# A change to a kernel

A Trainium2 kernel in raw Bass. Each change is traced through the code before it is run; then its result is given, and at the end why.

## The inputs

From the reference program:

~~~python
kernel_name = 'mk_macaron_d1_jaxref_r8_83ef56'
~~~

The reference program's inputs, by name, type and shape:

~~~text
L0_attn_x: float32 [8, 512, 128]
L0_attn_wq: float32 [128, 128]
L0_attn_bq: float32 [128]
L0_attn_wk: float32 [128, 128]
L0_attn_bk: float32 [128]
L0_attn_wv: float32 [128, 128]
L0_attn_bv: float32 [128]
L0_attn_wo: float32 [128, 128]
L0_attn_bo: float32 [128]
L0_attn_gamma: float32 [128]
L0_attn_beta: float32 [128]
L0_ffn_router_w: float32 [64, 128]
L0_ffn_w_gate: float32 [64, 128, 96]
L0_ffn_w_up: float32 [64, 128, 96]
L0_ffn_w_down: float32 [64, 96, 128]
L0_ffn_ws_gate_up: float32 [128, 192]
L0_ffn_ws_down: float32 [96, 128]
~~~

## The kernel

This version passes the check below. Parts that the changes do not touch are left out, as marked.

~~~python
from contextlib import ExitStack
import concourse.bass as bass
from concourse import mybir
F32 = mybir.dt.float32
BF16 = mybir.dt.bfloat16
U32 = mybir.dt.uint32
I32 = mybir.dt.int32
ALU = mybir.AluOpType
ACT = mybir.ActivationFunctionType
X = mybir.AxisListType.X
P = 128
def macaron_kernel(nc, x_in, wq, bq, wk, bk, wv, bv, wo, bo, gamma, beta,
                   router_w, w_gate, w_up, w_down, ws_gate_up, ws_down, out):
    B, S, D = x_in.shape
    T = B * S
    NT = T // P
    E, _, F = w_gate.shape
    K8, C = 8, 64
    NP2 = E // 2
    GT = 4
    NG = NT // GT
    NQ = E // 4
    XW = D + E
    H, HD = 16, 8
    HS = S // H
    NH = P // HS
    NPART = 3
    LR = NPART * (NPART + 1) // 2 * HD
    CR = P // 2
    ER = CR + LR
    MR = ER + HD
    BT = 4
    NB = T // BT
    HC = C // 2
    EG = P // HC
    NK = E // EG
    SCALE = float(HD) ** -0.5
    MINUS_ONES = -(1.0 + 0x3F80 * 2.0 ** -23 + 2.0 ** -8)
    LN_EPS = 1e-5
    NBUF = 4
    NPB = 8
    HEAD = 6
    AW = 19072
    assert NH * HS == P and C * 2 == P and T % (P * GT) == 0
    x_rows = x_in.rearrange("b s d -> (b s) d")
    out_rows = out.rearrange("b s d -> (b s) d")
    xw_dram = [nc.dram_tensor(f"dispatch_rows{p}", [T, XW], F32, kind="Internal").ap() for p in range(2)]
    parts_dram = nc.dram_tensor("qk_parts", [4, NH, 2 * NPART, P, HS], BF16, kind="Internal").ap()
    ctx_dram = nc.dram_tensor("ctx", [4, P, 512], F32, kind="Internal").ap()
    acc_dram = [nc.dram_tensor(f"sums{p}", [2 * T + 2 * P, D], F32, kind="Internal").ap() for p in range(2)]
    list_dram = [nc.dram_tensor(f"lists{p}", [2, E, HC], F32, kind="Internal").ap() for p in range(2)]
    with ExitStack() as ctx:
        def sb(name, shape, dt=F32):
            return ctx.enter_context(nc.sbuf_tensor(name, shape, dt))
        def sem(name):
            return ctx.enter_context(nc.semaphore(name))
        def wait(eng, s, value):
            if isinstance(s, Event):
                s, value = s.sem, value + s.base
            if isinstance(value, int) and value <= 0:
                return
            eng.wait_ge(s, value)
        def wait_each(eng, *waits):
            ready, taken = [], []
            for s, value in waits:
                if isinstance(s, Event):
                    s, value = s.sem, value + s.base
                if not isinstance(value, int):
                    count = eng.alloc_register()
                    eng.reg_mov(count, value)
                    taken.append(count)
                    value = count
                elif value <= 0:
                    continue
                ready.append((s, value))
            for s, value in ready:
                eng.wait_ge(s, value)
            for count in taken:
                eng.free_register(count)
        def wait_apart(eng, *waits):
            wait_each(eng, (s_cst, 1), *waits)
        x_sb = sb("x_sb", [P, NT, D])
        z_sb = sb("z_sb", [P, NT * D])
        xT_all = z_sb[:]
        wgu_sb = sb("wgu_sb", [P, E, 2 * F])
        wd_sb = sb("wd_sb", [F, E, D])
        wsgu_sb = sb("wsgu_sb", [P, 2 * F])
        wsd_sb = sb("wsd_sb", [F, D])
        rw_sb = sb("rw_sb", [E, D])
        rwT = sb("rwT", [P, E])
        ident = sb("ident", [P, P])
        identb = sb("identb", [P, P], BF16)
        weight_of = sb("weight_of", [P, P // BT], BF16)
        block_base = sb("block_base", [P, NB // 2])
        spare = sb("spare", [P, 2])
        count = [sb(f"count{i}", [P, 2]) for i in range(2)]
        first_of = sb("first_of", [P, 3 * P])
        group_of = sb("group_of", [P, 2, EG])
        picked = [sb(f"picked{i}", [P, 2, EG]) for i in range(2)]
        pick_r = [sb(f"pick{i}", [P, 2]) for i in range(2)]
        row_f = [sb(f"row_f{i}", [P, 4]) for i in range(2)]
        sidx = sb("sidx", [P, NP2], U32)
        sums_sb = sb("sums_sb", [P, 4 * D])
        sum_r = [sums_sb[:, i * 2 * D:(i + 1) * 2 * D] for i in range(2)]
        stats = sb("stats", [P, NT, 6])
        mv = sb("mv", [P, NT, 2])
        rstd = sb("rstd", [P, NT])
        power = sb("power", [P, NT])
        xn_sb = sb("xn_sb", [P, 2, GT, D])
        arena = sb("arena", [P, AW])
        used = [0]
        def carve(words, start=None):
            if start is not None:
                used[0] = start
            a = used[0]
            used[0] += words
            assert used[0] <= AW, used[0]
            return arena[:, a:a + words]
        d_r = [carve(GT * E) for _ in range(2)]
        e_r = [carve(GT * E) for _ in range(2)]
        top_r = [carve(GT * K8) for _ in range(2)]
        w_r = [carve(GT * E) for _ in range(2)]
        m_r = [carve(GT) for _ in range(2)]
        den_r = [carve(GT) for _ in range(2)]
        xT_r = [carve(GT * P) for _ in range(2)]
        gT = [carve(2 * P) for _ in range(2)]
        hT = [carve(2 * P) for _ in range(2)]
        sil = [carve(2 * F) for _ in range(2)]
        assert used[0] <= 2 * H * P
        lists = carve(2 * NT * E, 2 * H * P)
        key = lists[:, 0:NT * E // 2].bitcast(BF16)
        KT = lists[:, NT * E:NT * E + NB // 2]
        small = lists[0:E, NT * E + NB // 2:NT * E + NB // 2 + (3 + BT) * C]
        candidates = lists[0:E, NT * E + NB // 2 + (3 + BT) * C:NT * E + NB // 2 + (3 + 2 * BT) * C]
        block_top = small[:, 0:C]
        block_bits, block_key = [small[:, i * C:(i + 1) * C].bitcast(I32) for i in (1, 2)]
        block_bit = [small[:, (3 + b) * C:(4 + b) * C].bitcast(I32) for b in range(BT)]
        cand = carve(C)
        merged = carve(2 * C)
        slots = carve(C)
        kc = carve(NP2)
        tok_row = carve(NP2)
        gidx = carve(NP2).bitcast(U32)
        NGB = 16
        gat_at = used[0]
        gat_all = carve(NGB * XW)
        gat = [gat_all[:, k * XW:(k + 1) * XW] for k in range(NGB)]
        hid = [carve(2 * F) for _ in range(2)]
        y_r = [carve(2 * D) for _ in range(2)]
        same = [carve(3 * P) for _ in range(3)]
        shh = [carve(GT * P) for _ in range(2)]
        shu = [carve(GT * P) for _ in range(2)]
        QC = H * P
        q_st = [carve(QC // 2, 0 if i == 0 else None).bitcast(BF16) for i in range(NBUF)]
        k_st = [carve(QC // 2).bitcast(BF16) for i in range(NBUF)]
        p_r = [carve(H * HS) for _ in range(NPB)]
        v_all = carve(NBUF * NH * 4 * 32)
        v_r = [v_all[:, i * NH * 128:(i + 1) * NH * 128].rearrange("p (g k c) -> p g k c", g=NH, k=4) for i in range(NBUF)]
        list_row = lists
        shs = [xT_r[0], xT_r[1]]
        xn_r = [carve(P) for _ in range(2)]
        xTt_r = [carve(P) for _ in range(2)]
        qk_r = [carve(2 * P) for _ in range(2)]
        res_r = [carve(2 * P) for _ in range(2)]
        part_r = [carve(3 * P).bitcast(BF16) for _ in range(2)]
        ctx_r = [carve(H * HS) for _ in range(2)]
        num_r = [carve(P) for _ in range(2)]
        den2_r = [carve(P) for _ in range(2)]
        cT_r = [carve(P) for _ in range(2)]
        mx_r = [carve(NH * 4) for _ in range(2)]
        mhl_r = [carve(NH * 4).bitcast(BF16) for _ in range(2)]
        mT_r = [carve(P // 2).bitcast(BF16)[0:32, :] for _ in range(2)]
        PAIRS = ((0, 3, 0), (0, 2, 3 * HD), (0, 1, 5 * HD), (1, 3, 6 * HD), (2, 3, ER))
        def heads(stack, rows, g):
            return stack[rows, g * 512:(g + 1) * 512]
        wqk_raw = sb("wqk_raw", [P, 2 * D])
        wqk_sb = sb("wqk_sb", [P, 2 * D])
        wv_sb = sb("wv_sb", [P, D])
        wo_sb = sb("wo_sb", [P, D])
        bqk_sb = sb("bqk_sb", [P, 2])
        bv_sb = sb("bv_sb", [P, 32])
        bo_sb = sb("bo_sb", [P, D])
        gamma_sb = sb("gamma_sb", [P, D])
        beta_sb = sb("beta_sb", [P, D])
        statz = sb("statz", [P, NT, 6])
        mvz = sb("mvz", [P, NT, 2])
        rstdz = sb("rstdz", [P, NT])
        negm = sb("negm", [P, NT])
        psum = ctx.enter_context(nc.psum_tensor("psum", [P, 8 * 512], F32))
# ... lines 190 to 224 left out
            def __init__(self, name, p):
                self.sem, self.base = ffn_sems[name], p * totals[name]
# ... lines 227 to 300 left out
        def use(kind, t):
            if isinstance(t, int):
                return where[kind, t]
            return 5 * t + (where[kind, 10] - 50)
        def lap(n, r, ring, per):
            return n * (per // ring) + (per - r * (per // ring))
        block = ctx.enter_context(nc.Block())
        @block.sync
        def _(sp):
# ... lines 310 to 327 left out
            def expert_weights(c):
                w, t = ((w_gate, wgu_sb[:, :, 0:F]), (w_up, wgu_sb[:, :, F:2 * F]), (w_down, wd_sb))[c // 8]
                part = slice(c % 8 * E // 8, (c % 8 + 1) * E // 8)
                sp.dma_start(t[:, part, :], w.rearrange("e k n -> k e n")[:, part, :]).then_inc(s_wexp, 16)
            def store_weights(f, g, r):
                ts = f.tiles[g]
                wait(sp, f.w, g + 1)
                sp.dma_start(xw_dram[f.p].rearrange("(i p) c -> p i c", p=P)[:, ts.start:ts.stop, D:XW],
                             w_r[r].rearrange("p (i e) -> p i e", i=GT)[:, 0:len(ts), :]).then_inc(f.ws[r].sem, 16)
            def ffn(f):
                def store_w(g, r):
                    store_weights(f, g, r)
# ... lines 340 to 348 left out
                def store_base(g, r):
                    wait(sp, f.shx if g < NG - 3 else f.shl, g + 1 if g < NG - 3 else g - (NG - 3) + 1)
                    sp.dma_start(acc_dram[f.p][T:2 * T, :].rearrange("(i p) d -> p i d", p=P)[:, bass.ds(g * GT, GT), :],
                                 x_sb[:, bass.ds(g * GT, GT), :]).then_inc(f.base[r].sem, 16)
                def store_list(h):
                    wait(sp, f.lst, h + 1)
                    sp.dma_start(list_dram[f.p][h], slots[0:E, h * HC:(h + 1) * HC]).then_inc(f.lsd.sem, 16)
                def load_rows(c):
                    part = slice(c * 4 * P, (c + 1) * 4 * P)
                    sp.dma_start(list_row[:, part], list_dram[f.p].rearrange("(o h) e c -> o (h e c)", o=1)[:, part].to_broadcast([P, 4 * P]))\
                      .then_inc(f.lrow[c].sem, 16)
# ... lines 360 to 386 left out
            def attention():
                def max_rows(t, r):
                    sp.wait_ge(a_read, use("m", t) + 1)
                    sp.dma_start(q_st[r][MR:MR + 2, :], mT_r[r % 2]).then_inc(a_mrow[r], 16)
                def stack_store(t, r):
                    sp.wait_ge(a_parts, t + 1)
                    sp.dma_start(parts_dram[r].rearrange("g c p s -> p (g c) s"),
                                 part_r[r % 2].rearrange("p (c s) -> p c s", s=HS)).then_inc(a_pst, 16)
# ... lines 395 to 413 left out
                def stack_load(t, r):
                    wait_each(sp, (a_ST, 16 * (t - 3)), (a_pst, 16 * t + 16))
                    queries_load(t, r)
                    if isinstance(t, int) and t == 0:
                        return
                    keys_load(t, r)
                def ctx_store(t, r):
                    sp.wait_ge(a_cx, t + 1)
                    sp.dma_start(ctx_dram[r], ctx_r[r % 2]).then_inc(a_cst, 16)
                def ctx_load(t, r):
                    wait_each(sp, (a_use, use("o", t - 2) + 1 if not isinstance(t, int) or t >= 2 else 0),
                              (a_cst, 16 * t + 16))
                    for k, dst in enumerate((num_r, den2_r)):
                        src = ctx_dram[r].rearrange("(g x) c -> g (x c)", g=NH)[:, k * HD * 512:(k + 1) * HD * 512]
                        sp.dma_start(dst[r % 2].rearrange("p (g s) -> p g s", g=NH),
                                     src.rearrange("g (p s) -> p g s", s=HS)).then_inc(a_cd[r % 2], 16)
                sp.wait_ge(s_vini, 1)
                sp.wait_ge(s_kini, 1)
                def first_rest():
                    parts = parts_dram[0].rearrange("g c (d j) s -> (c d) g (j s)", d=HD)
                    for first, last, row in PAIRS[3:]:
                        n, src = (last - first) * HD, NPART * HD
                        sp.dma_start(q_st[0][row:row + n, :], parts[first * HD:last * HD]).then_inc(a_late, 16)
                        sp.dma_start(k_st[0][row:row + n, :], parts[src:src + n]).then_inc(a_late, 16)
# ... lines 438 to 446 left out
                def step(n, r, end=NT):
                    mid = not isinstance(n, int)
                    if mid or n + 3 < end:
                        stack_load(n + 3, (r + 3) % NBUF)
                    if mid or n >= 1:
                        ctx_store(n - 1, (r - 1) % NBUF)
                        ctx_load(n - 1, (r - 1) % NBUF)
                    if mid or n + 1 < end:
                        max_rows(n + 1, (r + 1) % NBUF)
                    if mid or n + 4 < end:
                        stack_store(n + 4, r)
                def store_tokens(g):
# ... lines 459 to 489 left out
        def _(pool):
# ... lines 491 to 526 left out
            def token_rstd(f, g):
                ts = f.tiles[g]
                tiles = slice(ts.start, ts.stop)
                wait(pool, f.aggr, ts.stop)
                pool.tensor_scalar(rstd[:, tiles], mv[:, tiles, 1], LN_EPS, None, ALU.add).then_inc(f.ve.sem, 1)
                wait(pool, f.ve, g + 1)
                pool.tensor_tensor(rstd[:, tiles], rstd[:, tiles], power[:, 0:len(ts)], ALU.pow).then_inc(f.rs.sem, 1)
# ... lines 534 to 546 left out
                def shared_mul(g, r):
                    wait(pool, f.shs, g + 1)
                    wait(pool, f.shc, g + 1)
                    wait(pool, f.sho, g - 1)
                    pool.tensor_tensor(shh[r][0:F, :], shs[r][0:F, :], shu[r][0:F, :], ALU.mult).then_inc(f.shh.sem, 1)
                def shared_add(g):
                    wait(pool, f.shy, g + 1)
                    xs = x_sb[:, g * GT:(g + 1) * GT, :]
                    pool.tensor_tensor(xs, xs, z_sb[:, g * GT * P:(g + 1) * GT * P].rearrange("p (i d) -> p i d", i=GT),
                                       ALU.add).then_inc(f.shx.sem, 1)
# ... lines 557 to 568 left out
                def gather(k):
                    wait(pool, f.gtp, (k - NGB) // 2 + 1 if k >= NGB else 0)
                    wait(pool, f.pk, (k - NGB) // 2 + 1 if k >= NGB else 0)
                    wait(pool, f.idx, 1 + k // NK)
                    pool.indirect_dma_start(out=gat[k % NGB], out_offset=None, in_=xw_dram[f.p],
                                            in_offset=bass.IndirectOffsetOnAxis(ap=gidx[:, k:k + 1], axis=0),
                                            ).then_inc(f.gat[k % NGB].sem, 16)
# ... lines 576 to 615 left out
            def clear_stacks():
                wait(pool, ffns[0].smc, NQ)
                pool.memset(v_all, 1.0).then_inc(s_vini, 1)
                pool.wait_ge(s_vini, 1)
            def center(t, r):
                if t == GT:
                    root(GT, NT)
                normal(t, r)
                residual(t, r)
            def root(first, last):
                nth = {1: 1, GT: 2, NT: 3}[last]
                pool.wait_ge(a_aggr, last)
                pool.tensor_scalar(rstd[:, first:last], mv[:, first:last, 1], LN_EPS, None, ALU.add).then_inc(a_ve, 1)
                pool.wait_ge(a_ve, nth)
                pool.tensor_tensor(rstd[:, first:last], rstd[:, first:last], power[:, first:last], ALU.pow).then_inc(a_rs, 1)
                pool.wait_ge(a_rs, nth)
            def normal(t, r):
                xt = x_sb[:, bass.ds(t, 1), :].rearrange("p a d -> p (a d)")
                wait(pool, a_use, use("x", t - 2) + 1 if not isinstance(t, int) or t >= 2 else 0)
                wait(pool, a_zb, t - 1)
                pool.tensor_tensor(xn_r[r % 2], xt, mv[:, bass.ds(t, 1), 0].to_broadcast([P, D]), ALU.subtract)\
# ... lines 637 to 640 left out
            def residual(t, r):
                xt = x_sb[:, bass.ds(t, 1), :].rearrange("p a d -> p (a d)")
                pool.wait_ge(a_xn, t + 1)
                pool.tensor_tensor(z_sb[:, bass.ds(t * P, P)], xn_r[r % 2], bo_sb[:], ALU.add).then_inc(a_zb, 1)
                pool.tensor_tensor(xt, xt, beta_sb[:], ALU.add).then_inc(a_xb, 1)
            def split(t, r):
# ... lines 647 to 649 left out
                waits = [(a_read, use("q", t) + 1)]
                if not isinstance(t, int) or t >= 2:
                    waits.append((a_pst, 16 * (t - 1)))
                if t == 2:
# ... lines 654 to 662 left out
            def attention():
# ... lines 664 to 670 left out
                def z_gamma(g):
                    ts = ffns[1].tiles[g]
                    z = z_sb[:, ts.start * P:ts.stop * P].rearrange("p (i d) -> p i d", d=P)
                    pool.wait_ge(a_zn, ts.stop)
                    pool.tensor_tensor(z, z, gamma_sb[:].unsqueeze(1).to_broadcast([P, len(ts), P]), ALU.mult).then_inc(a_fin1, 1)
                def context(t, r):
                    pool.wait_ge(a_rc, t + 1)
                    wait(pool, a_use, use("o", t - 2) + 1 if not isinstance(t, int) or t >= 2 else 0)
                    pool.tensor_tensor(cT_r[r % 2], num_r[r % 2], den2_r[r % 2], ALU.mult).then_inc(a_ct, 1)
                split(2, 2)
# ... lines 681 to 720 left out
        def _(dve):
            def variance(first, last, stat, aggr):
                for i in range(first, last):
                    wait(dve, stat, i + 1)
                    dve.bn_aggr(mv[:, i, :], stats[:, i, :]).then_inc(aggr.sem if isinstance(aggr, Event) else aggr, 1)
            def token_stats(f, g):
                for i in range(g * GT, (g + 1) * GT):
                    dve.bn_stats(stats[:, i, :], x_sb[:, i, :]).then_inc(f.stat.sem, 1)
                variance(g * GT, (g + 1) * GT, f.stat, f.aggr)
            def v_copy(t, r):
                dve.wait_ge(a_use, use("v", t) + 1)
                wait(dve, a_PV, 4 * (t - 3))
                b = bv_sb[:].rearrange("p (k c) -> p k c", k=4).unsqueeze(1).to_broadcast([P, NH, 4, HD])
                dve.tensor_tensor(v_r[r][:, :, :, 0:HD], bank[7][:, 0:P].rearrange("p (g k c) -> p g k c", g=NH, k=4),
                                  b, ALU.add).then_inc(a_read, 1)
# ... lines 736 to 747 left out
            def neg_mean(f, g):
                tiles = slice(f.tiles[g].start, f.tiles[g].stop)
                wait(dve, f.rs, g + 1)
                dve.scalar_tensor_tensor(out=negm[:, tiles], in0=mv[:, tiles, 0], scalar=-1.0, in1=rstd[:, tiles],
                                         op0=ALU.mult, op1=ALU.mult).then_inc(f.nb.sem, 1)
            def neg_max(f, g, r):
                n = len(f.tiles[g])
                lg = bank[2 + r][:, 0:n * E].rearrange("p (j e) -> p j e", j=n)
                wait(dve, f.lg, g + 1)
                wait(dve, f.ex, g - 1)
                dve.tensor_reduce(m_r[r][:, 0:n], lg, X, ALU.max, negate=True).then_inc(f.mx.sem, 1)
# ... lines 759 to 778 left out
            def ffn(f):
# ... lines 780 to 802 left out
                def link(ins):
                    step[0] += 1
                    ins.then_inc(f.rnd.sem, 1)
                    wait(dve, f.rnd, step[0])
                def top_list(dst, src, done=None, last=False):
                    for c in range(0, HC, 8):
# ... lines 809 to 811 left out
                        else:
                            link(dve.max(dst[:, c:c + 8], src))
                        if not (last and final):
                            if done and final:
                                wait(dve, done, 1)
                            link(dve.match_replace(src, dst[:, c:c + 8], src, 0.0))
                def top_blocks(h):
                    part = slice(h * HC, (h + 1) * HC)
                    top_list(cand[:, part], KT, last=h == 1)
                def merge_blocks(h):
                    part, first = slice(h * HC, (h + 1) * HC), 2 * h * HC
                    link(dve.tensor_copy(merged[0:E, first:first + HC], cand[0:E, part]))
                    link(dve.tensor_copy(merged[0:E, first + HC:first + 2 * HC], cand[E:2 * E, part]))
                    top_list(block_top[:, part], merged[0:E, 0:first + 2 * HC], last=h == 1)
# ... lines 826 to 841 left out
                def top_tokens(h):
                    top_list(slots[0:E, h * HC:(h + 1) * HC], candidates[:, 0:(h + 1) * BT * HC], f.lst, last=h == 1)
# ... lines 844 to 850 left out
                def shared_add(g):
                    wait(dve, f.shy, g + 1)
                    xs = x_sb[:, g * GT:(g + 1) * GT, :]
                    dve.tensor_tensor(xs, xs, z_sb[:, g * GT * P:(g + 1) * GT * P].rearrange("p (i d) -> p i d", i=GT),
                                      ALU.add).then_inc(f.shl.sem, 1)
# ... lines 856 to 904 left out
                def sum_copy(q):
                    r = q % 2
                    wait(dve, f.sm, q + 1)
                    wait(dve, f.sca, 16 * 2 * (q - 1))
                    dve.tensor_copy(sum_r[r], bank[6][:, 0:2 * D]).then_inc(f.smc.sem, 1)
# ... lines 910 to 924 left out
                        sum_copy(q)
                    if q + 2 < NQ:
                        match(q + 2)
                    if q:
                        sum_copy(q)
                    if q + 2 < NQ:
                        pick(q + 2)
                    if q == 0:
                        open_blocks(1)
                    if q == 1:
                        top_tokens(1)
                    if q == 2:
                        indices(1)
                assert step[0] == totals["list_step"], step[0]
                def next_stats(g, now=False):
                    dve.wait_ge(s_xl[g], 16)
                    for j in range(GT):
                        dve.bn_stats(stats[:, bass.ds(g * GT + j, 1), :].rearrange("p a c -> p (a c)"),
                                     x_sb[:, bass.ds(g * GT + j, 1), :].rearrange("p a d -> p (a d)")).then_inc(a_stat, 1)
                        if now:
                            variance(j, j + 1, a_stat, a_aggr)
                if f.p == 1:
                    return
                for i in range(NBUF):
                    dve.memset(k_st[i][3 * P // 4:P, :].bitcast(F32), MINUS_ONES).then_inc(s_kset, 1)
                    dve.memset(q_st[i][CR:ER, QC // 2:QC], 0.0).then_inc(s_kset, 1)
                dve.wait_ge(s_kset, 2 * NBUF)
                for i in range(NBUF):
                    ins = dve.memset(k_st[i][CR:ER, 0:QC // 2], 0.0)
                ins.then_inc(s_kini, 1)
                dve.wait_ge(s_watt, 16 * 13)
                for i in range(2):
                    dve.tensor_copy(wqk_sb[:, i * D:(i + 1) * D].rearrange("k (d j) -> k d j", d=HD),
                                    wqk_raw[:, i * D:(i + 1) * D].rearrange("k (j d) -> k d j", d=HD)).then_inc(s_wqk, 1)
                next_stats(0, True)
                next_stats(1)
                next_stats(2)
                dve.wait_ge(s_vini, 1)
                split(0, 0)
                v_copy(0, 0)
                next_stats(3)
                next_stats(4)
                split(1, 1)
                v_copy(1, 1)
                for g in range(5, NG):
                    next_stats(g)
            def attention():
                variance(GT, NT, a_stat, a_aggr)
                def row_max(t, r, p):
                    dve.wait_ge(a_S, 8 * t + (p + 1))
                    src = psum[:, (p % 2) * 1024:(p % 2) * 1024 + 1024].rearrange("p (a k) -> p a k", a=2)
                    dve.tensor_reduce(mx_r[r % 2][:, p:p + 9:8], src, X, ALU.max).then_inc(a_mx, 1)
                def max_high(t, r):
                    dve.wait_ge(a_mx, 8 * t + 8)
                    dve.tensor_copy(mhl_r[r % 2][:, 0:4 * NH], mx_r[r % 2]).then_inc(a_hi, 1)
                def max_low(t, r):
                    dve.wait_ge(a_hi, t + 1)
                    dve.tensor_tensor(mhl_r[r % 2][:, 4 * NH:8 * NH], mx_r[r % 2], mhl_r[r % 2][:, 0:4 * NH],
                                      ALU.subtract).then_inc(a_hl, 1)
                def ctx_div(t, r):
                    dve.wait_ge(a_cd[r % 2], lap(t, r % 2, 2, 16 * 2))
                    dve.reciprocal(den2_r[r % 2], den2_r[r % 2]).then_inc(a_rc, 1)
                    if t < NT - 2:
                        return
                    dve.wait_ge(a_rc, t + 1)
                    wait(dve, a_use, use("o", t - 2) + 1)
                    dve.tensor_tensor(cT_r[r % 2], num_r[r % 2], den2_r[r % 2], ALU.mult).then_inc(a_ctl, 1)
                def z_add(t):
                    dve.wait_ge(a_use, use("o", t) + 1)
                    dve.wait_ge(a_zb, t + 1)
                    z = z_sb[:, bass.ds(t * P, P)]
                    dve.tensor_tensor(z, bank[7][:, 0:P], z, ALU.add).then_inc(a_read, 1)
                def z_stats(t):
                    dve.wait_ge(a_read, use("o", t) + 1)
                    dve.bn_stats(statz[:, bass.ds(t, 1), :].rearrange("p a c -> p (a c)"),
                                 z_sb[:, bass.ds(t * P, P)]).then_inc(a_zs, 1)
                for p in range(8):
                    row_max(0, 0, p)
                    if p == 3:
                        v_copy(2, 2)
                max_high(0, 0)
                max_low(0, 0)
                for p in range(HEAD):
                    row_max(1, 1, p)
                def z_var(g):
                    for t in ffns[1].tiles[g]:
                        dve.wait_ge(a_zs, t + 1)
                        dve.bn_aggr(mvz[:, t, :], statz[:, t, :]).then_inc(a_za, 1)
                def z_neg_mean(g):
                    ts = ffns[1].tiles[g]
                    tiles = slice(ts.start, ts.stop)
                    dve.wait_ge(a_zrs, g + 1)
                    dve.scalar_tensor_tensor(out=negm[:, tiles], in0=mvz[:, tiles, 0], scalar=-1.0, in1=rstdz[:, tiles],
                                             op0=ALU.mult, op1=ALU.mult).then_inc(a_znm, 1)
                def x_add(g):
                    ts = ffns[1].tiles[g]
                    z = z_sb[:, ts.start * P:ts.stop * P].rearrange("p (i d) -> p i d", d=P)
                    xs = x_sb[:, ts.start:ts.stop, :]
                    dve.wait_ge(a_xb, ts.stop)
                    dve.wait_ge(a_fin1, g + 1)
                    dve.tensor_tensor(xs, xs, z, ALU.add).then_inc(a_fin, 1)
                def x_stats(g, first=0, last=GT):
                    dve.wait_ge(a_fin, g + 1)
                    for i in ffns[1].tiles[g][first:last]:
                        dve.bn_stats(stats[:, i, :], x_sb[:, i, :]).then_inc(ffns[1].stat.sem, 1)
                def x_var(g):
                    ts = ffns[1].tiles[g]
                    variance(ts.start, ts.stop, ffns[1].stat, ffns[1].aggr)
                def xT_copy(g):
                    f = ffns[1]
                    wait(dve, f.xtp, g + 1)
                    wait(dve, f.xns[g % 2], 16 * (g // 2 + 1))
                    dve.tensor_copy(xT_all[:, g * GT * P:(g + 1) * GT * P], bank[g % 2][:]).then_inc(f.xts.sem, 1)
                def scored(g):
                    neg_max(ffns[1], g, g % 2)
                def routed(g):
                    top(ffns[1], g, g % 2)
                for n in range(NT):
                    r = n % NBUF
                    at = lambda k: (r + k) % NBUF
                    for p in range(8):
                        ahead, part = divmod(HEAD + p, 8)
                        if n + 1 + ahead < NT:
                            row_max(n + 1 + ahead, at(1 + ahead), part)
                            if part == 7:
                                max_high(n + 1 + ahead, at(1 + ahead))
                                max_low(n + 1 + ahead, at(1 + ahead))
                        if p == 0 and n >= 6 and n % GT == 2:
                            z_var((n - 6) // GT)
                        if p == 1 and n >= 8 and n % GT == 0:
                            neg_mean(ffns[1], (n - 8) // GT)
                        if p == 2 and n >= 2:
                            ctx_div(n - 2, at(-2))
                        if p == 3 and n >= 6 and n % GT == 2:
                            z_neg_mean((n - 6) // GT)
                        if p == 3 and n >= 7 and n % GT == 3:
                            x_add((n - 7) // GT)
                        if p == 3 and n + 3 < NT:
                            v_copy(n + 3, at(3))
                        if p in (5, 6) and n >= 7 and n % GT == 3:
                            x_stats((n - 7) // GT, 2 * (p - 5), 2 * (p - 4))
                        if p == 6 and n >= 2:
                            z_add(n - 2)
                        if p == 7 and n >= 7 and n % GT == 3:
                            x_var((n - 7) // GT)
                        if n == NT - 2 and p == 1:
                            xT_copy(0)
                        if n == NT - 2 and p == 7:
                            xT_copy(1)
                            scored(0)
                        if n == NT - 1 and p == 1:
                            xT_copy(2)
                            scored(1)
                            routed(0)
                        if n == NT - 1 and p == 4:
                            xT_copy(3)
                            scored(2)
                            ctx_div(NT - 2, (NT - 2) % NBUF)
                            routed(1)
                    if n >= 2:
                        z_stats(n - 2)
                z_add(NT - 2)
                z_stats(NT - 2)
                z_var(7)
                neg_mean(ffns[1], 6)
                routed(2)
                z_neg_mean(7)
                scored(3)
                routed(3)
                scored(4)
                ctx_div(NT - 1, (NT - 1) % NBUF)
                scored(5)
                x_add(7)
                x_stats(7)
                x_var(7)
                z_add(NT - 1)
                z_stats(NT - 1)
                z_var(8)
                neg_mean(ffns[1], 7)
                z_neg_mean(8)
                routed(4)
                x_add(8)
                x_stats(8)
                x_var(8)
                scored(6)
                routed(5)
                neg_mean(ffns[1], 8)
                scored(7)
                routed(6)
                routed(7)
                scored(8)
                routed(8)
            ffn(ffns[0])
            attention()
            ffn(ffns[1])
        @block.scalar
        def _(act):
            def route_exps(f, g, r, first=0, last=GT):
                ts = f.tiles[g][first:last]
                if first == 0:
                    wait(act, f.mx, g + 1)
                    wait(act, f.es, g - 1)
                    wait(act, f.rep, f.tiles[g - 2].stop if g >= 2 else 0)
                for j in range(first, first + len(ts)):
                    ins = act.activation(e_r[r][:, j * E:(j + 1) * E], bank[2 + r][:, j * E:(j + 1) * E], ACT.Exp,
                                         bias=m_r[r][:, j:j + 1])
                if ts.stop == f.tiles[g].stop:
                    ins.then_inc(f.ex.sem, 1)
            def ffn(f):
                def normalise(g, r):
                    wait(act, f.nb, g + 1)
                    wait(act, f.xns[r], 16 * (g // 2))
                    wait(act, f.xtp, g - 1)
                    for j in range(GT):
                        t = g * GT + j
                        ins = act.activation(xn_sb[:, r, j, :], x_sb[:, t, :], ACT.Identity,
                                             scale=rstd[:, t:t + 1], bias=negm[:, t:t + 1])
                    ins.then_inc(f.xn.sem, 1)
                    wait(act, f.xn, g + 1)
                    act.dma_start(xw_dram[f.p].rearrange("(i p) c -> p i c", p=P)[:, g * GT:(g + 1) * GT, 0:D],
                                  xn_sb[:, r, :, :]).then_inc(f.xns[r].sem, 16)
                def transposed(g, r):
                    wait(act, f.xtp, g + 1)
                    act.activation(xT_all[:, g * GT * P:(g + 1) * GT * P], bank[r][:], ACT.Copy).then_inc(f.xts.sem, 1)
                if f.p == 0:
                    normalise(0, 0)
                    normalise(1, 1)
                    transposed(0, 0)
                    for g in range(NG):
                        if g + 2 < NG:
                            normalise(g + 2, g % 2)
                        if g + 1 < NG:
                            transposed(g + 1, (g + 1) % 2)
                        route_exps(f, g, g % 2)
                def shared_up(g, r):
                    wait(act, f.shp, g + 1)
                    wait(act, f.shh, g - 1)
                    act.activation(shs[r][0:F, :], bank[r][0:F, :], ACT.Silu).then_inc(f.shs.sem, 1)
                    act.activation(shu[r][0:F, :], bank[2 + r][0:F, :], ACT.Copy).then_inc(f.shc.sem, 1)
                def shared_out(g, r):
                    wait(act, f.sho, g + 1)
                    act.activation(z_sb[:, bass.ds(g * (GT * P), GT * P)], bank[4 + r][:], ACT.Copy, scale=0.5).then_inc(f.shy.sem, 1)
                shared_up(0, 0)
                shared_up(1, 1)
                shared_out(0, 0)
                with act.Fori(1, NG // 2) as i:
                    for r in range(2):
                        shared_up(2 * i + r, r)
                        shared_out(2 * i + (r - 1), 1 - r)
                shared_out(NG - 1, 1)
                def weigh(q):
                    r = q % 2
                    wait(act, f.y, q + 1)
                    wait(act, f.pk, q + 1)
                    wait(act, f.sm, q - 1)
                    for j in range(2):
                        act.activation(y_r[r][:, j * D:(j + 1) * D], bank[1][:, j * D:(j + 1) * D], ACT.Copy,
                                       scale=pick_r[r][:, j:j + 1]).then_inc(f.ys.sem, 1)
                def slots_copy(q):
                    r = q % 2
                    wait(act, f.gtp, q + 1)
                    wait(act, f.gu, q - 1)
                    act.activation(gT[r], bank[0][:, 0:2 * P], ACT.Copy).then_inc(f.gts.sem, 1)
                def silu(q):
                    r = q % 2
                    wait(act, f.gu, q + 1)
                    wait(act, f.hid, q - 1)
                    act.activation(sil[r].rearrange("p (j c) -> p j c", j=2),
                                   bank[2 + r][:, 0:4 * F].rearrange("p (j c) -> p j c", j=2)[:, :, 0:F],
                                   ACT.Silu).then_inc(f.sil.sem, 1)
                def hidden_copy(q):
                    r = q % 2
                    wait(act, f.htp, q + 1)
                    wait(act, f.y, q - 1)
                    act.activation(hT[r][0:F, :], bank[4][0:F, 0:2 * P], ACT.Copy).then_inc(f.htc.sem, 1)
                slots_copy(0)
                silu(0)
                slots_copy(1)
                hidden_copy(0)
                for q in range(NQ):
                    if q + 1 < NQ:
                        silu(q + 1)
                    weigh(q)
                    if q + 2 < NQ:
                        slots_copy(q + 2)
                    if q + 1 < NQ:
                        hidden_copy(q + 1)
            def attention():
                def xT_copy(t, r):
                    act.wait_ge(a_use, use("x", t) + 1)
                    act.activation(xTt_r[r % 2], bank[7][:, 0:P], ACT.Copy).then_inc(a_read, 1)
# ... lines 1216 to 1222 left out
                def max_copy(t, r):
                    act.wait_ge(a_use, use("m", t) + 1)
                    if not isinstance(t, int) or t >= 2:
                        act.wait_ge(a_mrow[(r - 2) % NBUF], lap(t - 2, (r - 2) % NBUF, NBUF, 16))
                    act.activation(mT_r[r % 2], bank[7][0:32, 0:P // 2].bitcast(BF16), ACT.Copy).then_inc(a_read, 1)
                def ctx_copy(t, r):
                    act.wait_ge(a_PV, 4 * t + 4)
                    if not isinstance(t, int) or t >= 2:
                        act.wait_ge(a_cd[r % 2], lap(t - 2, r % 2, 2, 16 * 2))
                    act.activation(ctx_r[r % 2], bank[6][:, :], ACT.Copy).then_inc(a_cx, 1)
                def z_norm(t):
                    z = z_sb[:, t * P:(t + 1) * P]
                    act.wait_ge(a_znm, t // GT + 1 if t < NT - 1 else NG + 1)
                    act.activation(z, z, ACT.Identity, scale=rstdz[:, t:t + 1], bias=negm[:, t:t + 1]).then_inc(a_zn, 1)
# ... lines 1237 to 1283 left out
                def turned(g):
                    ts = f.tiles[g]
                    wait(act, f.xtp, g + 1)
                    if g < NG - 2:
                        wait(act, f.xns[g % 2], 16 * (g // 2 + 1))
                    act.activation(xT_all[:, ts.start * P:ts.stop * P], bank[g % 2][:, 0:len(ts) * P], ACT.Copy)\
                       .then_inc(f.xts.sem, 1)
                def z_norms(ts):
                    for t in ts:
                        z_norm(t)
                def x_norms(ts):
                    for t in ts:
                        x_norm(t)
# ... lines 1297 to 1318 left out
        def _(pe):
            def transposes(f, g, r, first=0, last=GT):
                ts = f.tiles[g][first:last]
                if first == 0:
                    wait(pe, f.xn, g + 1)
                    wait(pe, f.xts, g - 1)
                for t in ts:
                    kept = f.p == 0 or t >= NT - 2 * GT
                    tokens = xn_sb[:, t // GT % 2, t % GT, :] if kept else z_sb[:, t * P:(t + 1) * P]
                    j = t - f.tiles[g].start
                    ins = pe.transpose(bank[r][:, j * P:(j + 1) * P], tokens, ident[:])
                if ts.stop == f.tiles[g].stop:
                    ins.then_inc(f.xtp.sem, 1)
            def logits(f, g, r, first=0, last=GT):
                ts = f.tiles[g][first:last]
                if first == 0:
                    wait(pe, f.xts, g + 1)
                    wait(pe, f.ex, g - 1)
                for t in ts:
                    j = t - f.tiles[g].start
                    ins = pe.matmul(bank[2 + r][:, j * E:(j + 1) * E], xT_all[:, t * P:(t + 1) * P], rwT[:],
                                    start=True, stop=True)
                if ts.stop == f.tiles[g].stop:
                    ins.then_inc(f.lg.sem, 1)
# ... lines 1343 to 1350 left out
                def up(g, r):
                    wait(pe, f.shc, g - 1)
                    pe.matmul(bank[r][0:F, :], wsgu_sb[:, 0:F], xT_all[:, bass.ds(g * (GT * P), GT * P)],
                              start=True, stop=True)
                    pe.matmul(bank[2 + r][0:F, :], wsgu_sb[:, F:2 * F], xT_all[:, bass.ds(g * (GT * P), GT * P)],
                              start=True, stop=True).then_inc(f.shp.sem, 1)
# ... lines 1357 to 1398 left out
                down(NG - 2, 0)
                down(NG - 1, 1)
                pe.wait_ge(s_wexp, 16 * 24)
                def slots_t(q):
                    r = q % 2
                    wait(pe, f.gts, q)
                    for j in range(2):
                        k = 2 * q + j
                        wait(pe, f.gat[k % NGB], 16 * (k // NGB + 1))
                        ins = pe.transpose(bank[0][:, j * P:(j + 1) * P], gat[k % NGB][:, 0:D], ident[:])
                    ins.then_inc(f.gtp.sem, 1)
                def gate_up(q):
                    r = q % 2
                    wait(pe, f.gts, q + 1)
                    wait(pe, f.hid, q - 1)
                    for j in range(2):
                        for i in range(EG):
                            e = q % (NQ // 2) * 2 * EG + j * EG + i
                            ins = pe.matmul(bank[2 + r][i * HC:(i + 1) * HC, j * 2 * F:(j + 1) * 2 * F],
                                            gT[r][:, j * P + i * HC:j * P + (i + 1) * HC], wgu_sb[:, e, :],
                                            start=True, stop=True, tile_position=(0, i * HC))
                    ins.then_inc(f.gu.sem, 1)
                def hidden_t(q):
                    r = q % 2
                    wait(pe, f.hid, q + 1)
                    wait(pe, f.htc, q)
                    for j in range(2):
                        ins = pe.transpose(bank[4][0:F, j * P:(j + 1) * P], hid[r][:, j * F:(j + 1) * F], ident[:])
                    ins.then_inc(f.htp.sem, 1)
                def down_e(q):
                    r = q % 2
                    wait(pe, f.htc, q + 1)
                    wait(pe, f.ys, 2 * q)
                    for j in range(2):
                        for i in range(EG):
                            e = q % (NQ // 2) * 2 * EG + j * EG + i
                            ins = pe.matmul(bank[1][i * HC:(i + 1) * HC, j * D:(j + 1) * D],
                                            hT[r][0:F, j * P + i * HC:j * P + (i + 1) * HC], wd_sb[:, e, :],
                                            start=True, stop=True, tile_position=(0, i * HC))
                    ins.then_inc(f.y.sem, 1)
                def sums(q):
                    r = q % 2
                    a, b = same[q % 3][:, 0:P], same[q % 3][:, P:3 * P]
                    wait(pe, f.eq, 2 * q + 2)
                    wait(pe, f.ys, 2 * q + 2)
                    wait(pe, f.smc, q)
                    pe.matmul(bank[6][:, 0:D], a, y_r[r][:, 0:D], start=True, stop=False)
                    pe.matmul(bank[6][:, 0:D], b[:, 0:P], y_r[r][:, D:2 * D], start=False, stop=True)
                    pe.matmul(bank[6][:, D:2 * D], b[:, P:2 * P], y_r[r][:, D:2 * D], start=True, stop=True)\
                      .then_inc(f.sm.sem, 1)
                wait(pe, f.shc, NG)
                slots_t(0)
                gate_up(0)
                slots_t(1)
                wait(pe, f.shy, NG)
                hidden_t(0)
                for q in range(NQ):
                    if q + 1 < NQ:
                        gate_up(q + 1)
                    down_e(q)
                    if q == 2:
                        places(1)
                    if q + 2 < NQ:
                        slots_t(q + 2)
                    if q + 1 < NQ:
                        hidden_t(q + 1)
                    sums(q)
            pe.wait_ge(s_cst, 2)
            pe.wait_ge(s_wr, 16)
            pe.transpose(bank[7][:, 0:E], rw_sb[:], ident[0:E, 0:E]).then_inc(s_rwp, 1)
            def attention():
                def misc(kind, t):
                    i = use(kind, t)
                    wait(pe, a_read, i)
                def xT(t, r):
                    pe.wait_ge(a_xn, t + 1)
                    misc("x", t)
                    pe.transpose(bank[7][:, 0:P], xn_r[r % 2], ident[:]).then_inc(a_use, 1)
                def qk(t, r):
                    misc("q", t)
                    for i in range(2):
                        ins = pe.matmul(bank[7][:, i * P:(i + 1) * P], wqk_sb[:, i * D:(i + 1) * D], xTt_r[r % 2],
                                        start=True, stop=True)
                    ins.then_inc(a_use, 1)
                def v(t, r):
                    misc("v", t)
                    for g in range(NH):
                        for jj in range(4):
                            ins = pe.matmul(bank[7][jj * 32:(jj + 1) * 32, g * 32:(g + 1) * 32],
                                            xTt_r[r % 2][:, g * HS:(g + 1) * HS],
                                            wv_sb[:].rearrange("e (k jj d) -> e jj k d", k=4, jj=4)[:, jj, :, :],
                                            start=True, stop=True, tile_position=(0, jj * 32))
                    ins.then_inc(a_use, 1)
                def maxT(t, r):
                    pe.wait_ge(a_hl, t + 1)
                    misc("m", t)
                    pe.transpose(bank[7][0:32, 0:P // 2].bitcast(BF16), mhl_r[r % 2], identb[:]).then_inc(a_use, 1)
                def proj(t, r):
                    if isinstance(t, int) and t >= NT - 2:
                        pe.wait_ge(a_ctl, t - (NT - 3))
                    else:
                        pe.wait_ge(a_ct, t + 1)
                    misc("o", t)
                    pe.matmul(bank[7][:, 0:D], cT_r[r % 2], wo_sb[:], start=True, stop=True).then_inc(a_use, 1)
                def scores(t, r, p):
                    g, qt = p // 4, p % 4
                    if p == 0:
                        pe.wait_ge(a_stk[r], lap(t, r, NBUF, 16 * 16) - (16 * 4 if r == 0 else 0))
                    wait(pe, a_mx, 8 * t + (p - 1))
                    low, high = slice(0, LR), slice(CR, ER)
                    cols = slice(qt * P, (qt + 1) * P)
                    pe.matmul(bank[2 * p % 4][:, :], heads(q_st[r], low, g)[:, cols], heads(k_st[r], low, g),
                              start=True, stop=True, tile_position=(0, 0))
                    pe.matmul(bank[2 * p % 4 + 1][:, :], heads(q_st[r], high, g)[:, cols], heads(k_st[r], high, g + 2),
                              start=True, stop=True, tile_position=(CR, 0)).then_inc(a_S, 1)
                def scores_t(t, r, tau):
                    kt, g = tau // 4, tau % 4
                    if tau == 0:
                        pe.wait_ge(a_mrow[r], lap(t, r, NBUF, 16))
                    if tau == 0 and isinstance(t, int) and t == 0:
                        pe.wait_ge(a_late, 16 * 4)
                    wait(pe, a_P, 16 * t + (tau - 1))
                    rows = slice(0, MR + 2)
                    keys = heads(k_st[r], rows, g)[:, kt * P:(kt + 1) * P]
                    pe.matmul(bank[4 + tau % 2][:, :], keys, heads(q_st[r], rows, g), start=True, stop=True)\
                      .then_inc(a_ST, 1)
                def pv(t, r, kt):
                    pe.wait_ge(a_P, 16 * t + (4 * kt + 4))
                    if kt == 0:
                        wait(pe, a_cx, t)
                        pe.wait_ge(a_read, use("v", t) + 1)
                    for g in range(NH):
                        ins = pe.matmul(bank[6][32 * g:32 * g + 32, :], v_r[r][:, g, kt, :], p_r[(4 * kt + g) % NPB],
                                        start=(kt == 0), stop=(kt == 3), tile_position=(0, 32 * g))
                    ins.then_inc(a_PV, 1)
                def step(n, r, end=NT):
                    mid = not isinstance(n, int)
                    at = lambda k: (r + k) % NBUF
                    for tau in range(16):
                        if tau == 0 and (mid or n + 4 < end):
                            xT(n + 4, r)
                        if tau == 4 and (mid or n + 4 < end):
                            qk(n + 4, r)
                        if tau == 14 and (mid or n >= 2):
                            proj(n - 2, at(-2))
                        if not mid and n == NT - 2 and tau == 6:
                            pe.wait_ge(a_mx, 8 * NT)
                            transposes(ffns[1], 0, 0)
                        if not mid and (n, tau) in ((NT - 2, 11), (NT - 1, 2), (NT - 1, 10)):
                            g = 2 * (n - (NT - 2)) + tau // 8
                            transposes(ffns[1], g, g % 2)
                            logits(ffns[1], g - 1, (g - 1) % 2)
                        scores_t(n, r, tau)
                        if tau == 7 and (mid or n + 3 < end):
                            v(n + 3, at(3))
                        if tau == 11 and (mid or n + 1 < end):
                            maxT(n + 1, at(1))
                        if tau == 3 and (mid or n >= 1):
                            pv(n - 1, at(-1), 3)
                        if tau % 4 == 3 and tau > 3:
                            pv(n, r, tau // 4 - 1)
                        if tau % 4 == 1:
                            ahead, p = divmod(HEAD + tau // 2, 8)
                            if mid or n + 1 + ahead < end:
                                scores(n + 1 + ahead, at(1 + ahead), p)
                                scores(n + 1 + ahead, at(1 + ahead), p + 1)
                pe.wait_ge(s_wqk, 2)
                wait(pe, ffns[0].smc, NQ)
                def prep(t):
                    xT(t, t)
                    qk(t, t)
                    if t < 3:
                        v(t, t)
                for t in range(2):
                    prep(t)
                for p in range(8):
                    if p == 1:
                        xT(2, 2)
                    if p == 2:
                        qk(2, 2)
                    if p == 4:
                        v(2, 2)
                    if p == 5:
                        xT(3, 3)
                    if p == 6:
                        qk(3, 3)
                    scores(0, 0, p)
                for p in range(HEAD):
                    scores(1, 1, p)
                    if p == 0:
                        maxT(0, 0)
                for n in range(NBUF):
                    step(n, n)
                with pe.Fori(1, NT // NBUF - 1) as i:
                    for r in range(NBUF):
                        step(NBUF * i + r, r)
                for n in range(NT - NBUF, NT):
                    step(n, n % NBUF)
                f = ffns[1]
                proj(NT - 2, (NT - 2) % NBUF)
                pv(NT - 1, (NT - 1) % NBUF, 3)
                logits(f, 3, 1)
                transposes(f, 4, 0)
                transposes(f, 5, 1)
                logits(f, 4, 0)
                logits(f, 5, 1)
                proj(NT - 1, (NT - 1) % NBUF)
                transposes(f, 6, 0)
                logits(f, 6, 0)
                transposes(f, 7, 1)
                logits(f, 7, 1)
                transposes(f, 8, 0)
                logits(f, 8, 0)
            ffn(ffns[0])
            attention()
            ffn(ffns[1])
_INS = ["L0_attn_x", "L0_attn_wq", "L0_attn_bq", "L0_attn_wk", "L0_attn_bk", "L0_attn_wv", "L0_attn_bv", "L0_attn_wo",
        "L0_attn_bo", "L0_attn_gamma", "L0_attn_beta", "L0_ffn_router_w", "L0_ffn_w_gate", "L0_ffn_w_up",
        "L0_ffn_w_down", "L0_ffn_ws_gate_up", "L0_ffn_ws_down"]
def kernel(**inputs):
    import numpy as np
    import concourse.bacc as bacc
    from concourse.bass_utils import run_bass_kernel_spmd
    nc = bacc.Bacc("TRN2", target_bir_lowering=False, num_devices=1)
    arrays, args = {}, []
    for name in _INS:
        a = np.ascontiguousarray(inputs[name])
        arrays[f"in_{name}"] = a
        args.append(nc.dram_tensor(f"in_{name}", a.shape, mybir.dt.from_np(a.dtype), kind="ExternalInput").ap())
    out = nc.dram_tensor("out_x", inputs["L0_attn_x"].shape, F32, kind="ExternalOutput").ap()
    macaron_kernel(nc, *args, out)
    r = run_bass_kernel_spmd(nc, [arrays], core_ids=[0])
    return r.results[0]["out_x"]
~~~

## The check

Each version is built for the chip and then run in the instruction-level simulator with its race detector on. The run must end, and the outputs must be finite and agree with the reference within bounds. A version can fail by a data race, a semaphore race, a deadlock, NaN or inf, wrong values, a read of memory that it has not written, or a refusal by the build. The simulator fills memory that was never written with NaN and refuses most reads of bytes that still belong to an earlier tile.

## Change 1, to the kernel above

~~~diff
--- before.py
+++ after.py
@@ -39,7 +39,7 @@
     LN_EPS = 1e-5
     NBUF = 4
     NPB = 8
-    HEAD = 6
+    HEAD = 4
     AW = 19072
     assert NH * HS == P and C * 2 == P and T % (P * GT) == 0
     x_rows = x_in.rearrange("b s d -> (b s) d")
@@ -1541,10 +1541,10 @@
                             qk(n + 4, r)
                         if tau == 14 and (mid or n >= 2):
                             proj(n - 2, at(-2))
-                        if not mid and n == NT - 2 and tau == 6:
+                        if not mid and n == NT - 2 and tau == 9:
                             pe.wait_ge(a_mx, 8 * NT)
                             transposes(ffns[1], 0, 0)
-                        if not mid and (n, tau) in ((NT - 2, 11), (NT - 1, 2), (NT - 1, 10)):
+                        if not mid and (n, tau) in ((NT - 2, 14), (NT - 1, 2), (NT - 1, 10)):
                             g = 2 * (n - (NT - 2)) + tau // 8
                             transposes(ffns[1], g, g % 2)
                             logits(ffns[1], g - 1, (g - 1) % 2)
~~~

### Trace

1. Hunks.
- Hunk 1: `HEAD = 6` becomes 4. It sets how many score parts of the next tile run ahead. It touches the part numbering of `scores` on the Tensor queue (PSUM banks 0-3, `a_S`, `a_stk`) and of `row_max`, `max_high`, `max_low` on the Vector queue (`a_mx`, `a_hi`, `a_hl`).
- Hunk 2a: in `step` on PE, the tail wait `pe.wait_ge(a_mx, 8 * NT)` and `transposes(ffns[1], 0, 0)` (bank 0, `xtp`) move from tau 6 to tau 9 of step NT-2.
- Hunk 2b: the next transposes and logits of step NT-2 move from tau 11 to tau 14.

2. PE score schedule, `ahead, p = divmod(HEAD + tau // 2, 8)` at tau 1, 5, 9, 13. With 4: tau 1 gives tile n+1 parts 4,5; tau 5 gives parts 6,7; tau 9 gives tile n+2 parts 0,1; tau 13 gives parts 2,3. The prologue issues tile 1 parts 0-3 and step 0 begins with part 4, so no part is skipped or repeated. In a middle step the numbering continues the same way.

3. Vector schedule, `divmod(HEAD + p, 8)`: p=0..3 reduce tile n+1 parts 4..7, and p=4..7 reduce tile n+2 parts 0..3. The prologue reduces tile 1 parts 0-3. Both queues visit the parts in the same order, so `a_S` at `8 * t + (p + 1)` names the right matmul. This numbering is consistent.

4. Could a score bank be overwritten early? Part p uses banks `2*p%4` and the next, shared with part p-2. `wait(pe, a_mx, 8 * t + (p - 1))` requires part p-2 to be reduced. At tau 9, part 0 of n+2 needs 8(n+2)-1, which is part 6 of n+1, reduced at Vector p=2. That wait closes the bank question.

5. Does `maxT(n+1)` at tau 11 still receive its input? `max_high` and `max_low` now follow part 7 at Vector p=3 instead of p=1. Part 7 is issued at PE tau 5, ahead of tau 11. `v_copy(n+3)` at p=3 follows them and needs `v` from tau 7, also ahead of tau 11. The middle steps show no cycle here. `scores` part 0 waits for `a_stk` later than before, at tau 9 instead of tau 5, which only relaxes it.

6. Now the last trips. At n=NT-2, PE issues tile NT-1 parts 4,5 after tau 1 and parts 6,7 after tau 5. At tau 9 and 13 the target tile is NT, so `n + 1 + ahead < end` is false. At tau 9, before `scores_t`, PE waits for `a_mx >= 8 * NT`. This needs all eight `row_max` of tile NT-1, the last being part 7. The matmul for part 7 is issued already; its reduction is the remaining condition.

7. Where does the Vector queue stand? In step NT-2: p=0 reduces part 4, p=1 reduces part 5. Then, still at p=1, `if n == NT - 2 and p == 1: xT_copy(0)` runs. Parts 6 and 7 come only at p=2 and p=3. When Vector reaches `xT_copy(0)`, `a_mx` is 8(NT-1)+6 = 8·NT-2.

8. What does `xT_copy(0)` wait for? `wait(dve, f.xtp, g + 1)` with g=0 and f=`ffns[1]`: the first `xtp` increment of the second pass. It comes from `transposes(ffns[1], 0, 0)`, whose `ins.then_inc(f.xtp.sem, 1)` stands behind the tau 9 wait. The printed attention code has no earlier group-0 transpose for `ffns[1]`, and `xT_copy(0)` reads bank 0, which that transpose fills.

9. Does either side escape? Vector waits for `xtp`; PE at tau 9 waits for two more `a_mx` increments. Only `row_max` increments `a_mx` in the printed lines, and its remaining calls are behind the blocked Vector wait. The Trainium skill's PSUM page calls the Vector queue strict FIFO, so p=2 cannot pass p=1. With 6, part 7 was reduced at p=1 just before the copy, so the old placement had no cycle. The move to tau 9 corrects only the PE side.

10. Hunk 2b: 14//8 is 1, so g=1 as with tau 11, and `logits` group 0 follows. It keeps its `xts` and `ex` waits in `transposes` and `logits`. It lies after the block and is never reached.

11. Left-out lines include parts of `split`, `queries_load`, `keys_load`, `qk_copy` and the `where` table; none is needed for the cycle. The banks and semaphore counts before step NT-2 closed. The cycle between `a_mx` and `xtp` depends on no timing, so every schedule meets it. The forecast is a deadlock in step NT-2, with Vector at `xT_copy(0)` and PE at `pe.wait_ge(a_mx, 8 * NT)`.

Verdict before the run: it deadlocks (chance of passing: 2 in 100).

### Result

The version deadlocked.

~~~text
DeadlockException: Deadlock detected!
simulate(): machine quiescent with 7 timeline(s) still parked — deadlock:
  Core 0: DVE waits for PE, PE waits for DVE.
  The program has branches, so an instruction said to be still to come may never run.
  Core 0: DVE is stuck at I-4909 (EventSemaphore, just before kernel.py:1037): xT_in_psum (Sem121) is 8 and must be >= 9. PE I-10501 (Matmult, kernel.py:1329) would add 1, but comes 4 instructions after I-10497, where PE is stuck; 8 more instructions would add to it.
  Core 0: PE is stuck at I-10497 (EventSemaphore, just before kernel.py:1329): a_max_ready (Sem234) is 254 and must be >= 256. DVE I-4912 (TensorReduce, kernel.py:976) would add 1, but comes 2 instructions after I-4909, where DVE is stuck; 1 more instruction would add to it.
  Core 0: ACT is stuck at I-7748 (Activation, kernel.py:1266): a_scoresT_in_psum (Sem239) is 489 and must be >= 490. PE I-10503 (Matmult, kernel.py:1523) would add 1, but comes 5 instructions after I-10497, where PE is stuck; 22 more instructions would add to it.
  Core 0: SP is stuck at I-1043 (DMACopy, kernel.py:390): a_misc_read (Sem218) is 155 and must be >= 156. ACT I-7753 (Activation, kernel.py:1227) would add 1, but comes 3 instructions after I-7748, where ACT is stuck; 4 more instructions would add to it.
  Core 0: PL is stuck at I-2350 (EventSemaphore, just before kernel.py:679): a_recip (Sem245) is 28 and must be >= 29. DVE I-4914 (Reciprocal, kernel.py:986) would add 1, but comes 3 instructions after I-4909, where DVE is stuck; 3 more instructions would add to it.
~~~

## Trying a fix

Steps 6 to 9 found it: DVE stands before `xT_copy(0)` at `xT_in_psum` 8 of 9, PE at `a_max_ready` 254 of 256. `HEAD = 4` set it off by putting the last two reductions at p=2 and p=3; the copy has to follow p=3.

~~~diff
--- before.py
+++ after.py
@@ -1068,5 +1068,5 @@
                         if p == 7 and n >= 7 and n % GT == 3:
                             x_var((n - 7) // GT)
-                        if n == NT - 2 and p == 1:
+                        if n == NT - 2 and p == 3:
                             xT_copy(0)
                         if n == NT - 2 and p == 7:
~~~

Part 7 heads Vector p=3, so `a_mx` reaches 256 before the copy, and the tau 9 transposes can raise `xtp`. `max_low` also precedes the copy, so `maxT` at tau 11 is fed; `logits` of group 0 waits only at tau 14, after `proj`. No count changes. The new risk is `ctx_div` and `z_neg_mean` now before the copy, whose producers partly lie in left-out Pool lines; they likely need nothing behind tau 14. Chance of passing: 88 in 100.

The patched version passed the check.

The pass confirms the cause and, for the simulator, hunk 2 and the new part numbering, as one whole; no run tested a hunk alone, and the patched version was not run on a chip. The patch cures the fault and keeps the change. It gives up the early copy: `ctx_div` and `z_neg_mean` now precede it. `z_neg_mean` waits for `a_zrs`, whose source is left out, so for it only the pass shows that nothing it needs stands behind the copy. `ctx_div` waits for `a_cd`, which the printed `ctx_load` raises on the sync queue; it also precedes part 7, so its bound is the PE wait at tau 9, not tau 14. The copy has to follow only the reduction of part 7 at the top of p = 3, not all of p = 3: a call just after the last `max_low` (not run) would spare `z_neg_mean`.

## Why change 1 failed

The deciding rule comes from the code: each queue's wait precedes, in program order, the instruction that the other needs. With `HEAD = 6`, part 7 was reduced at the top of p = 1, just ahead of the copy, and that protected these lines. The Trainium skill's page on debugging hangs lists unsatisfiable semaphore waits as a cause of hangs, so a chip would hang too (not run).

The trace in hindsight. The forecast of a deadlock was right. Steps 7 to 9 decided it, and they hold but for the last sentence of step 9: with `HEAD = 4` PE issues part 7 at tau 5, so a wait at tau 6 would also have stood behind it, and the PE side needed no correction. Steps 4 and 5 recount correctly: part 6 falls at p = 2 and part 7 at p = 3. The result bears out step 11, that the unprinted lines are not needed for the cycle.

To carry over. When a change shifts how far work runs ahead, recompute at which trip each increment that a hand-placed tail call depends on now falls, and check that no such call waits, directly or through another queue, for an increment that its own queue makes only later.
